# A change to a kernel

A Trainium2 kernel in Tile. Each change is traced through the code before it is run; then its result is given, and at the end why.

## The inputs

From the reference program:

~~~python
kernel_name = 'mk_flamingo_gated_d2_seqx_r4_c6ae40'
~~~

The reference program's inputs, by name, type and shape:

~~~text
x: float32 [16, 128, 512]
ctx_512: float32 [16, 128, 128]
g_xattn: float32 [2]
g_ffn: float32 [2]
L0_xattn_Wq: float32 [2048, 512]
L0_xattn_w_kc_q: float32 [16, 128, 384]
L0_xattn_w_kc_kv: float32 [16, 128, 128]
L0_xattn_W_qr: float32 [16, 384, 64]
L0_xattn_W_kr: float32 [16, 128, 64]
L0_xattn_Wo: float32 [512, 2048]
L0_ffn_Wr: float32 [512, 8]
L0_ffn_br: float32 [8]
L0_ffn_W1: float32 [512, 2048]
L0_ffn_b1: float32 [2048]
L0_ffn_W2: float32 [2048, 512]
L0_ffn_b2: float32 [512]
L0_ffn_A1: float32 [8, 16, 512]
L0_ffn_B1: float32 [8, 2048, 16]
L0_ffn_A2: float32 [8, 16, 2048]
L0_ffn_B2: float32 [8, 512, 16]
L1_xattn_Wq: float32 [512, 512]
L1_xattn_Wkv_expand: float32 [1024, 128]
L1_xattn_Wout: float32 [512, 512]
L1_ffn_U: float32 [8, 512, 64]
L1_ffn_V: float32 [8, 64, 512]
L1_ffn_W1: float32 [512, 512]
L1_ffn_b1: float32 [512]
L1_ffn_W2: float32 [512, 8]
L1_ffn_b2: float32 [8]
~~~

## The kernel

This version passes the check below. Parts that the changes do not touch are left out, as marked.

~~~python
from contextlib import ExitStack
import concourse.bass as bass
import concourse.tile as tile
from concourse import mybir
from concourse.bass import ts
from concourse.masks import make_causal_mask, make_identity
from concourse._compat import with_exitstack
F32 = mybir.dt.float32
AF = mybir.ActivationFunctionType
ALU = mybir.AluOpType
AX = mybir.AxisListType
PSUM = bass.MemoryType.PSUM
P = 128
NB = 16
D = 512
ND = D // P
GB = 4
NG = NB // GB
GT = GB * P
H = 16
NPAIR = H // 2
R = 64
QC = 3
FF = 2048
NF = FF // P
E = 8
ER = 16
LORA_SCALE = 2.0
HD = 32
# ... lines 30 to 32 left out
AHEAD = 2
# ... lines 34 to 37 left out
def kernel_body(
    ctx: ExitStack,
    tc: tile.TileContext,
    x, kvc, g_x, g_f,
    wq, wcqT, wqr, wckv, woT, wkr, sin_t, cos_t,
# ... lines 43 to 46 left out
):
    nc = tc.nc
    const = ctx.enter_context(tc.tile_pool(name="const", bufs=1))
    xp = ctx.enter_context(tc.tile_pool(name="xp", bufs=1))
    wp = ctx.enter_context(tc.tile_pool(name="wp", bufs=1))
    lnp = ctx.enter_context(tc.tile_pool(name="lnp", bufs=2))
    ps_mm = ctx.enter_context(tc.tile_pool(name="ps_mm", bufs=4, space=PSUM))
    ps_tr = ctx.enter_context(tc.tile_pool(name="ps_tr", bufs=2, space=PSUM))
    ps_acc = ctx.enter_context(tc.tile_pool(name="ps_acc", bufs=2, space=PSUM))
    def mm_tile(name):
        return ps_mm.tile([P, 512], F32, tag="mm", name=name)
    def tr_tile(name):
        return ps_tr.tile([P, 512], F32, tag="tr", name=name)
    def acc_tile(name):
        return ps_acc.tile([P, 512], F32, tag="acc", name=name)
    flip = [0]
    def evacuate(dst, src):
        flip[0] ^= 1
        if flip[0]:
            nc.vector.tensor_copy(dst, src)
        else:
            nc.scalar.copy(dst, src)
    ident = const.tile([P, P], F32, name="ident")
    make_identity(nc, ident)
    mv1 = const.tile([P, NB, 2], F32, name="mv1")
    rstd1 = const.tile([P, NB], F32, name="rstd1")
    eps_t = const.tile([P, 1], F32, name="eps_t")
    nc.gpsimd.memset(eps_t, EPS)
# ... lines 75 to 90 stand in the diff
    bias2_sb = const.tile([P, D], F32, name="bias2_sb")
    mw2_sb = const.tile([P, ND, K2], F32, name="mw2_sb")
    mb1_sb = const.tile([P, ND], F32, name="mb1_sb")
    mb2_sb = const.tile([P, K2], F32, name="mb2_sb")
    def layernorm_T(layer, g):
        n = f"{layer}_{g}"
        xnT = lnp.tile([P, ND, GT], F32, tag="xnT", name=f"xnT_{n}", bufs=1)
# ... lines 98 to 104 stand in the diff
        nc.vector.reciprocal(rstd, rstd)
# ... lines 106 to 112 stand in the diff
            for c in range(ND):
                nc.tensor.transpose(tr[:, ts(c, P)], xn[:, ts(c, P)], ident)
            evacuate(xnT[:, :, ts(i, P)], tr.rearrange("p (c t) -> p c t", t=P))
        return xnT
    ordered = [False]
    def matmul(*args, **kw):
        ins = nc.tensor.matmul(*args, **kw)
        if ordered[0]:
            tc.keep_in_program_order(ins)
    def transpose(*args):
        ins = nc.tensor.transpose(*args)
        if ordered[0]:
            tc.keep_in_program_order(ins)
    def send(dst, src):
        ins = nc.sync.dma_start(out=dst, in_=src)
        if ordered[0]:
            tc.keep_in_program_order(ins)
    def residual(b, ps, gate):
        nc.vector.scalar_tensor_tensor(xt[b], ps, gate, xt[b], ALU.mult, ALU.add)
    def exp_normalised(small, src, dst, n):
# ... lines 133 to 137 left out
        for i in range(4):
            nc.scalar.activation(
                dst[:, ts(i, P)], src[:, ts(i, P)], AF.Exp,
                bias=nmx[:, i : i + 1], accum_out=den[:, i : i + 1],
            )
        rden = small.tile([P, 4], F32, tag="rden", name=f"rden_{n}")
        nc.vector.reciprocal(rden, den)
        d3 = dst.rearrange("p (i l) -> p i l", l=P)
        nc.gpsimd.tensor_tensor(
            d3, d3, rden.unsqueeze(2).to_broadcast([P, 4, P]), ALU.mult
# ... lines 148 to 155 stand in the diff
    def measure(g):
        q = Group()
        q.g = g
        q.mv = lnp.tile([P, GB, 2], F32, tag="mv", name=f"mv_f0_{g}")
        for i in range(GB):
            st = lnp.tile([P, 6], F32, tag="st", name=f"st_f0_{g}_{i}")
            nc.vector.bn_stats(st, xt[g * GB + i])
            nc.vector.bn_aggr(q.mv[:, i, :], st)
        q.rstd = lnp.tile([P, GB], F32, tag="rstd", name=f"rstd_f0_{g}")
        nc.scalar.activation(q.rstd, q.mv[:, :, 1], AF.Sqrt, bias=eps_t)
        nc.vector.reciprocal(q.rstd, q.rstd)
        return q
    def blocks(q, xb, behind=None):
        q.xb = xb
        for i in range(GB):
            xn = lnp.tile([P, D], F32, tag="xn", name=f"xn_f0_{q.g}_{i}")
            nc.vector.tensor_scalar(
                xn, xt[q.g * GB + i], q.mv[:, i, 0:1], q.rstd[:, i : i + 1],
                ALU.subtract, ALU.mult,
            )
            turned = nc.vector.transpose(
                xb[:, :, i, :], xn.rearrange("p (c t) -> p c t", t=P)
            )
            if behind is not None:
                tc.add_manual_dep(
                    turned.ins, behind.ins.name,
# ... lines 182 to 185 left out
    def turn_blocks(q):
        q.xnT = lnp.tile([P, ND, GT], F32, tag="xnT", name=f"xnT_f0_{q.g}", bufs=1)
        whole = q.xnT.rearrange("p c (i t) -> p (c i) t", i=GB)
        mine = q.xb.rearrange("p c i t -> p (c i) t")
        for t in range(NK):
            for k in range(NK):
                send(whole[ts(k, BK), :, ts(t, BK)], mine[ts(t, BK), :, ts(k, BK)])
    def route(q):
        g, xnT = q.g, q.xnT
        r_ps = mm_tile(f"r_ps{g}")
        for i in range(GB):
            for c in range(ND):
                matmul(
                    r_ps[:, ts(i, E)], xnT[:, c, ts(i, P)], wr_sb[:, c, :],
                    start=(c == 0), stop=(c == ND - 1),
                )
        def small(name, w=E):
            shape = [P, GB, w] if w > 1 else [P, GB]
            return bp.tile(shape, F32, tag=name, name=f"{name}_{g}")
# ... lines 205 to 207 left out
        nc.vector.tensor_tensor(
            pr, r_ps[:, : GB * E].rearrange("p (i e) -> p i e", e=E),
            br_sb.unsqueeze(1).to_broadcast([P, GB, E]), ALU.add,
# ... lines 211 to 216 left out
        nc.vector.tensor_reduce(tot, pr, AX.X, ALU.add)
        nc.vector.reciprocal(tot, tot)
        nc.vector.tensor_tensor(pr, pr, per_token(tot), ALU.mult)
        w_k = []
        trio = bp.tile([P, 3, GB, E], F32, tag="trio", name=f"trio_{g}")
        for k in range(2):
# ... lines 223 to 226 left out
            nc.vector.tensor_tensor(
                sel, sel, order.unsqueeze(1).to_broadcast([P, GB, E]), ALU.mult
            )
            first = small(f"first{k}", 1)
            nc.vector.tensor_reduce(first, sel, AX.X, ALU.max)
            nc.vector.tensor_tensor(sel, sel, per_token(first), ALU.is_equal)
            if k == 0:
                nc.vector.scalar_tensor_tensor(pr, sel, -4.0, pr, ALU.mult, ALU.add)
            w_k.append(w)
        ratio, q.first, q.both = small("ratio", 1), small("gw0", 1), small("gws", 1)
        nc.vector.reciprocal(ratio, w_k[0])
        nc.vector.tensor_tensor(ratio, ratio, w_k[1], ALU.mult)
        nc.vector.tensor_tensor(q.both, w_k[0], w_k[1], ALU.add)
        nc.vector.tensor_scalar(q.both, q.both, gate_f[0], None, ALU.mult)
        nc.vector.tensor_scalar(q.first, w_k[0], gate_f[0], None, ALU.mult)
        nc.vector.tensor_copy(trio[:, 2], per_token(ratio))
        rows = bp.tile([P, 3 * GB * E], F32, tag="rows", name=f"rows_{g}")
        nc.vector.transpose(rows, trio.rearrange("p w i e -> p (w i e)"))
        q.chosen = wd.tile([3, GB, E, P], F32, name=f"chosen_{g}")
        by_row = q.chosen.rearrange("w i e t -> (i e) w t")
        for t in range(NK):
            send(
                by_row[:, :, ts(t, BK)],
                rows[ts(t, BK)].rearrange("p (w t) -> p w t", w=3),
            )
    def send_chosen(q):
        selT = fh.tile([P, 3, GT], F32, tag="selT", name=f"selT_{q.g}")
        flat = selT.rearrange("p w (i t) -> p (w i) t", i=GB)
        for e in range(E):
            row = q.chosen[:, :, e, :].rearrange("w i t -> (w i) t")
            send(flat[ts(e, ER)], row.partition_broadcast(ER))
        q.selT = [selT[:, w] for w in range(3)]
        q.ratioT = q.selT[2]
    def quarter_tokens(q):
        g, xnT = q.g, q.xnT
        b11, b12 = xnT[:, :2, lo], xnT[:, :2, hi]
        b21, b22 = xnT[:, 2:, lo], xnT[:, 2:, hi]
        sides = fh.tile([P, 4, 2, half], F32, tag="T", name=f"T_{g}")
        t_1, t_2, t_3, t_4 = [sides[:, n] for n in range(4)]
        nc.vector.tensor_tensor(t_1, b12, b11, ALU.subtract)
        nc.vector.tensor_tensor(t_2, b22, t_1, ALU.subtract)
        nc.gpsimd.tensor_tensor(t_3, b22, b12, ALU.subtract)
        nc.vector.tensor_tensor(t_4, b21, t_2, ALU.subtract)
        q.rhs = [b11, b21, t_4, t_1, t_2, t_3, b22]
    with tc.tile_pool(name="a0", bufs=2) as ap, tc.tile_pool(name="a0s", bufs=3) as sp:
        cos_sb = ap.tile([P, P], F32, name="cos_sb", bufs=1)
# ... lines 273 to 279 stand in the diff
            rot = ap.tile([P, GB, P], F32, tag="e", name=f"rot_{g}", bufs=3)
            half = P // 2
            cos_b = cos_sb.unsqueeze(1).to_broadcast([P, GB, P])
            nc.gpsimd.tensor_tensor(kvr, kv, cos_b, ALU.mult)
            for lo, hi in ((0, half), (half, 0)):
                nc.gpsimd.tensor_tensor(
                    rot[:, :, lo : lo + half], kv[:, :, hi : hi + half],
                    sin_sb[:, lo : lo + half].unsqueeze(1).to_broadcast([P, GB, half]),
                    ALU.mult,
                )
            nc.gpsimd.tensor_tensor(
                kvr[:, :, :half], kvr[:, :, :half], rot[:, :, :half], ALU.subtract
            )
            nc.gpsimd.tensor_tensor(
# ... lines 294 to 346 stand in the diff
                wq_p = fp.tile([P, 2, D], F32, tag="wq", name=f"wq_{p}")
                wcq_p = fp.tile([P, 2, QC, P], F32, tag="wcq", name=f"wcq_{p}")
                wqr_p = fp.tile([P, 2, QC, R], F32, tag="wqr", name=f"wqr_{p}")
                hs = slice(2 * p, 2 * p + 2)
                nc.sync.dma_start(
# ... lines 352 to 357 left out
                    out=wq_p,
                    in_=wq[2 * p * P : (2 * p + 2) * P, :].rearrange("(h p) d -> p h d", p=P),
                )
                loaded.append((wq_p, wcq_p, wqr_p))
            load_pair(0)
# ... lines 363 to 370 stand in the diff
            nc.scalar.activation(gates, gates, AF.Tanh)
            def fold_first(p):
                _, wcq_p, wqr_p = loaded[p]
                m_sb = fp.tile([P, 2, R], F32, tag="m", name=f"m_{p}")
                for j in range(2):
# ... lines 376 to 383 left out
            def fold_second(p, m_sb):
                wq_p = loaded[p][0]
                for j in range(2):
# ... lines 387 to 392 left out
                    nc.scalar.copy(
                        fq[:, :, ts(2 * p + j, R)],
# ... lines 395 to 399 left out
            kvr_0 = rope(0, kv_0)
            tr = tr_tile("kvtr_0")
            for i in range(GB):
                nc.tensor.transpose(tr[:, ts(i, P)], kvr_0[:, i, :], ident)
            kvT_0 = ap.tile([P, GT], F32, tag="kvT", name="kvT_0", bufs=1)
            evacuate(kvT_0, tr)
            for p in range(NPAIR):
                m_now = m_next
# ... lines 408 to 443 stand in the diff
            (bias1_sb, f_b1.rearrange("(c p) -> p c", p=P)),
            (bias2_sb, f_b2.partition_broadcast(P)),
            (mw2_sb, m_w2.rearrange("(c p) e -> p c e", p=P)),
            (mb1_sb, m_b1.rearrange("(c p) -> p c", p=P)),
            (mb2_sb, m_b2.partition_broadcast(P)),
        ):
            nc.sync.dma_start(out=t, in_=src)
        def latents(g):
            tr = acc_tile(f"kvtr_{g}")
            for i in range(GB):
                transpose(tr[:, ts(i, P)], roped[g][:, i, :], ident)
            kvT = ap.tile([P, GT], F32, tag="kvT", name=f"kvT_{g}", bufs=1)
# ... lines 456 to 472 stand in the diff
            eTs[b] = rp.tile([P, H, P], F32, tag="eT", name=f"eT_{b}")
            for t in range(4):
                e = ap.tile([P, 4 * P], F32, tag="e", name=f"e_{b}_{t}", bufs=3)
                exp_normalised(sp, scores[t], e, f"a0_{b}_{t}")
                nc.vector.transpose(
                    eb[:, 4 * t : 4 * t + 4, :], e.rearrange("p (n l) -> p n l", l=P)
                )
            ebs[b] = eb
        def carry(b):
            for q in range(NK):
                for k in range(NK):
# ... lines 484 to 490 stand in the diff
                    c_ps, roped[g][0][:, i, :],
# ... lines 492 to 514 stand in the diff
                near, far = ts(u, P), ts(u + NF // 2, P)
                for n, (half, cols) in enumerate(((0, near), (1, near), (1, far), (0, far))):
                    rows = slice(half * 2 * P, (half + 1) * 2 * P)
                    send(q[:, n], f_w1[rows, cols].rearrange("(c p) f -> p c f", p=P))
            else:
                for n in range(2):
                    rows = slice((u - NF // 2 + n * NF // 2) * P, (u - NF // 2 + n * NF // 2 + 1) * P)
                    send(
                        q[:, 2 * n : 2 * n + 2],
                        f_w2[rows].rearrange("p (h c f) -> p h c f", h=2, c=2),
                    )
            sums = op.tile([P, 4, 2, P], F32, tag="wo", name=f"sums_{u}")
            return q, sums
        def sum_quarters(u, q, sums):
            a, b, c, d = [q[:, n] for n in range(4)]
            if u < NF // 2:
                parts = ((d, c, ALU.add), (sums[:, 0], a, ALU.subtract),
                         (a, d, ALU.subtract), (b, sums[:, 1], ALU.subtract))
            else:
                parts = ((b, a, ALU.subtract), (d, sums[:, 0], ALU.subtract),
                         (d, b, ALU.subtract), (c, sums[:, 1], ALU.subtract))
            for n, (x0, x1, what) in enumerate(parts):
                nc.gpsimd.tensor_tensor(sums[:, n], x0, x1, what)
        def keep_quarters(u, q, sums):
            if u < NF // 2:
                send(w1_kept[u][:, :3], q[:, :3])
                send(w1_kept[u][:, 3:], sums)
            else:
                c = u - NF // 2
                flat = sums.rearrange("p n c f -> p n (c f)")
                for n in range(4):
                    send(w2_kept[n][:, c, :], flat[:, n])
        w1_kept = [wd.tile([P, 7, 2, P], F32, name=f"w1_{u}") for u in range(NF // 2)]
        w2_kept = [wd.tile([P, NF // 2, D // 2], F32, name=f"w2_{n}") for n in range(4)]
# ... lines 549 to 593 stand in the diff
                up_pools = ExitStack()
                fh = up_pools.enter_context(tc.tile_pool(name="f0h", bufs=1, side="right"))
                a1_sb = wf.tile([P, ND, E * ER], F32, name="a1_sb")
                b1_sb = wf.tile([P, FF], F32, name="b1_sb")
                a2_sb = wf.tile([P, NF, E * ER], F32, name="a2_sb")
                send(a1_sb, f_a1T.rearrange("(c p) r -> p c r", p=P))
                ring1 = wp.tile([P, 2, FF], F32, tag="w16", name="ring1")
                for m in range(2):
                    load_up(0, m)
                send(b1_sb, f_b1T)
# ... lines 604 to 634 stand in the diff
    b2_sb = fp.tile([P, D], F32, name="b2_sb")
    send(b2_sb, f_b2T)
    akv_sb = wp.tile([P, 2 * D], F32, tag="w4", name="akv_sb")
    send(akv_sb, a_wkvT)
    ring2 = wp.tile([P, 4, NF // 2, D // 2], F32, tag="w32a", name="ring2")
    s3 = ring2[:, 3]
    b2_d = fp.tile([P, D // 2], F32, name="b2_d")
    nc.vector.tensor_tensor(b2_d, b2_sb[:, : D // 2], b2_sb[:, D // 2 :], ALU.subtract)
    downs = []
    def load_down():
        n = len(downs)
        if n == 7 * NG:
            return
        w = ring2[:, n % 3]
        downs.append(w)
        near, far = f_w2[: FF // 2], f_w2[FF // 2 :]
        src = (
            near[:, lo], w2_kept[1], far[:, lo], w2_kept[2], w2_kept[0], far[:, hi],
# ... lines 653 to 656 left out
        send(w, src)
    for _ in range(3):
        load_down()
    def moments1(b):
        st = lnp.tile([P, 6], F32, tag="st", name=f"st_a1_{b}")
        nc.vector.bn_stats(st, xt[b])
        nc.vector.bn_aggr(mv1[:, b, :], st)
# ... lines 664 to 666 left out
    def spread(q):
        g = q.g
        t_ps = tr_tile(f"t_ps{g}")
        for c in range(ND):
            matmul(
                t_ps, a1_sb[:, c, :], q.xnT[:, c, :], start=(c == 0), stop=(c == ND - 1)
            )
        q.t1 = []
        for k in range(2):
            t = fh.tile([P, GT], F32, tag=f"t1_{k}", name=f"t1_{g}_{k}")
            nc.vector.scalar_tensor_tensor(
                t, t_ps, LORA_SCALE, q.selT[k], ALU.mult, ALU.mult
            )
            q.t1.append(t)
    def up_pair(q, m):
        g = q.g
        w = ups.pop((g, m))
        far = m + NF // 2
        bias, bias_f = bias1_sb[:, m : m + 1], bias1_sb[:, far : far + 1]
        ps = [tr_tile(f"hs_ps{g}_{m}_{n}") for n in range(2)]
        ps += [mm_tile(f"ht_ps{g}_{m}_{n}") for n in range(2)]
        def product(bank, cols, n):
            dst = ps[bank][:, cols]
            for c in range(2):
                matmul(dst, w[:, n, c, :], q.rhs[n][:, c, :], start=c == 0, stop=c == 1)
            return dst
# ... lines 693 to 713 left out
    def adapt_pair(q, m, bases):
        g = q.g
        if m == 0:
            q.near = fp.tile([P, NF // 2, 2, half], F32, tag="near", name=f"near_{g}")
            q.far = fp.tile([P, NF // 2, 2, half], F32, tag="far", name=f"far_{g}")
            q.s2 = fp.tile([P, NF // 2, half], F32, tag="s2", name=f"s2_{g}")
# ... lines 720 to 732 left out
        a11, a21, a22 = q.near[:, m, 0], q.near[:, m, 1], q.far[:, m, 1]
# ... lines 734 to 755 left out
    def down(q, n):
# ... lines 757 to 762 left out
        y_ps = (acc_tile if n else mm_tile)(f"fy_ps{g}_{n}")
        for i in range(2):
            dst = y_ps[:, ts(i, half)]
# ... lines 766 to 773 left out
        if n == 2:
            a12 = q.far[:, :, 0]
            nc.gpsimd.tensor_tensor(a12, a12, q.s2, ALU.subtract)
        targets = (
# ... lines 778 to 780 left out
        for i in range(2):
            for h, cols in targets:
                t = 2 * h + i
                dst = xt[g * GB + t][:, cols]
# ... lines 785 to 796 left out
    near = [False]
    def drain(dst, src):
# ... lines 799 to 802 left out
    def turned(layer, b, xn, dst):
        tr = tr_tile(f"xtr_{layer}_{b}")
        for c in range(ND):
            transpose(tr[:, ts(c, P)], xn[:, ts(c, P)], ident)
        drain(dst[:, :, ts(b % GB, P)], tr.rearrange("p (c t) -> p c t", t=P))
    kv, kvT, xa, ks, qs = {}, {}, {}, {}, {}
    def load_latents(g):
        kv[g] = le.tile([P, GB, P], F32, tag="kv", name=f"kv1_{g}", bufs=1)
        send(kv[g], kvc[g * GB : (g + 1) * GB].rearrange("b l d -> l b d"))
    def latents(g):
        tr = tr_tile(f"kv1tr_{g}")
        for i in range(GB):
            transpose(tr[:, ts(i, P)], kv[g][:, i, :], ident)
        kvT[g] = le.tile([P, GT], F32, tag="kvT", name=f"kv1T_{g}")
        drain(kvT[g], tr)
        if g + 1 < NG:
            load_latents(g + 1)
    def keys(g, c):
        k_ps = tr_tile(f"k1_ps{g}_{c}")
        matmul(k_ps, akv_sb[:, ts(c, P)], kvT[g], start=True, stop=True)
        k_c = le.tile([P, GT], F32, tag=f"k{c}", name=f"k1_{g}_{c}", bufs=1)
        drain(k_c, k_ps)
# ... lines 825 to 829 left out
    def standard(xb, g, mv, rstd, layer):
        wide = xb.rearrange("p (c i) t -> p c i t", c=ND)
        for i in range(GB):
            b = g * GB + i
            xn = lnp.tile([P, D], F32, tag="xn", name=f"xn_{layer}_{b}")
# ... lines 835 to 839 left out
        xa[g] = lnp.tile([P, ND, GT], F32, tag="xnT", name=f"xnT_a1_{g}", bufs=1)
        turn_all(xa[g].rearrange("p c (i t) -> p (c i) t", i=GB), xb)
    def queries(g, c):
        q_ps = tr_tile(f"q1_ps{g}_{c}")
# ... lines 844 to 849 left out
        drain(q_c, q_ps)
        qs.setdefault(g, []).append(q_c)
    vs, eTs, ebs, oTs = {}, {}, {}, {}
    def score(b):
        g, i = divmod(b, GB)
        v_ps = tr_tile(f"v1_ps{b}")
        matmul(
            v_ps, kvT[g][:, ts(i, P)], akv_sb[:, D:], start=True, stop=True
        )
        vs[b] = le.tile([P, D], F32, tag="v", name=f"v1_{b}", bufs=AHEAD + 1)
        nc.scalar.copy(vs[b], v_ps)
        scores = [mm_tile(f"s1_ps{b}_{j}") for j in range(4)]
        for jp in range(2):
            for c in range(ND):
                for j in (2 * jp, 2 * jp + 1):
                    rows = slice(j * HD, (j + 1) * HD)
                    matmul(
                        scores[j][:, ts(c, P)],
                        qs[g][c][rows, ts(i, P)], ks[g][c][rows, ts(i, P)],
                        start=True, stop=True,
                    )
        ebs[b] = eb
        for j in range(4):
            e = le.tile([P, 4 * P], F32, tag="e", name=f"e1_{b}_{j}", bufs=4)
            nc.vector.scalar_tensor_tensor(
                e.rearrange("p (c l) -> p c l", l=P),
                scores[j].rearrange("p (c l) -> p c l", l=P),
                scale, causal_b, ALU.mult, ALU.add,
            )
            exp_normalised(ls, e, e, f"a1_{b}_{j}")
            nc.vector.transpose(
                ebs[b][:, 4 * j : 4 * j + 4, :], e.rearrange("p (c l) -> p c l", l=P)
            )
    def carry(b):
        eTs[b] = late[:, 0] if b % 2 else eT_even
        for q in range(NK):
            for k in range(q + 1):
                send(eTs[b][ts(k, BK), :, ts(q, BK)], ebs[b][ts(q, BK), :, ts(k, BK)])
    def values(b):
        o_ps = acc_tile(f"o1_ps{b}")
# ... lines 890 to 899 left out
    def project(b):
        y_ps = acc_tile(f"y1_ps{b}")
        for c in range(ND):
            matmul(
                y_ps, oTs[b][:, ts(c, P)], aqo_sb[:, ND + c, :],
                start=(c == 0), stop=(c == ND - 1),
            )
        residual(b, y_ps, gate_x[1])
        st = lnp.tile([P, 6], F32, tag="st", name=f"st_f1_{b}")
        nc.vector.bn_stats(st, xt[b])
        nc.vector.bn_aggr(mvf[:, b, :], st)
# ... lines 911 to 941 left out
    def shares(g):
# ... lines 943 to 962 left out
        rows = ls.tile([P, GB * K2], F32, tag="rows", name=f"rows_{g}", bufs=1)
# ... lines 964 to 982 left out
    def mixture(b):
        g, i = divmod(b, GB)
        y_ps = acc_tile(f"my_ps{b}")
# ... lines 986 to 1030 left out
    for g in range(NG):
        last = g == NG - 1
        held = None
# ... lines 1034 to 1043 left out
        if last:
            deviations1(slice(0, g * GB))
            aqo_sb = wp.tile([P, 2 * ND, D], F32, tag="w16", name="aqo_sb")
            for n, w in enumerate((a_wqT, a_woT)):
                send(aqo_sb[:, n * ND : (n + 1) * ND, :], w.rearrange("(c p) d -> p c d", p=P))
        else:
# ... lines 1050 to 1052 left out
            turn_blocks(nxt)
        down(q, 0)
        adapt(q, NF // 2 - 1, held)
        bias_out(q)
        second_ranks(q)
        if last:
            break
        for n in range(1, 7):
# ... lines 1061 to 1064 left out
            elif n == 3:
                send_chosen(nxt)
            elif n == 6:
# ... lines 1068 to 1070 left out
    wf_pool.__exit__(None, None, None)
    le = ctx.enter_context(tc.tile_pool(name="l1e", bufs=2, side="right"))
    ls = ctx.enter_context(tc.tile_pool(name="l1s", bufs=3, side="right"))
# ... lines 1074 to 1076 left out
    mvf = ls.tile([P, NB, 2], F32, tag="mvf", name="mvf", bufs=1)
    rstdf = ls.tile([P, NB], F32, tag="rstdf", name="rstdf", bufs=1)
    blocks1 = [
        le.tile([P, H, P], F32, tag=tag, name=f"xb_a1_{g}", bufs=1)
        for g, tag in enumerate(("eb", "eT"))
# ... lines 1082 to 1090 left out
    latents(0)
# ... lines 1092 to 1094 left out
    eb = le.tile([P, H, P], F32, tag="eb", name="eb1", bufs=1)
    eT_even = le.tile([P, H, P], F32, tag="eT", name="eT1", bufs=1)
    nc.gpsimd.memset(eT_even, 0.0)
    score(0)
    for n in range(3, 5):
        down(q, n)
    carry(0)
    score(1)
# ... lines 1103 to 1109 stand in the diff
    nc.gpsimd.memset(late[:, 0], 0.0)
    carry(1)
    for n, w in enumerate((m_w1, m_vT, m_uT)):
        send(mw_sb[:, n * ND : (n + 1) * ND, :], w.rearrange("(c p) d -> p c d", p=P))
    standard(late[:, 1], 2, mv1, rstd1, "a1")
    for s in range(AHEAD, NB + AHEAD):
        b = s - AHEAD
        first, second, third = (0, 18, 14) if s < GB + AHEAD else (14, 28, 20)
        values(b)
        turn = s < NB and s % GB == 0
        if turn:
            latents(s // GB)
        take(s, first)
        if turn:
# ... lines 1124 to 1131 left out
        if s < NB:
            score(s)
            near[0] = True
        take(s + 0.5, second)
        near[0] = False
        project(b)
        take(s + 0.5, third)
        if s == AHEAD:
            for b1 in range(NB - GB, NB):
                moments1(b1)
            deviations1(slice(NB - GB, NB))
        if s == 6:
            standard(late[:, 1], 3, mv1, rstd1, "a1")
        elif s == 3:
# ... lines 1146 to 1148 left out
        if s < NB:
            carry(s)
        store(2)
    owed[0] = 0
    take(NB + AHEAD, 1000)
    ffn_tokens(NG - 1)
    for _, unit in hiddens(NG - 1):
        unit()
    for _, unit in all_ranks(NG - 1):
        unit()
    for g in (NG - 2, NG - 1):
        for _, unit in mixtures(g, 2 * (NG - 1 - g), 4):
# ... lines 1161 to 1166 left out
        np.float32(10000.0), np.arange(0, P, 2, dtype=np.float32) / np.float32(P)
# ... lines 1168 to 1172 left out
def kernel(**inputs):
# ... lines 1174 to 1213 left out
    for name, v in arrays.items():
        v = np.ascontiguousarray(v)
        sent[f"in_{name}"] = v
        aps.append(
            nc.dram_tensor(
# ... lines 1219 to 1221 left out
    aps.append(nc.dram_tensor("out_0", (NB, P, D), F32, kind="ExternalOutput").ap())
# ... lines 1223 to 1226 left out
~~~

## The check

Each version is built for the chip and then run in the instruction-level simulator with its race detector on. The run must end, and the outputs must be finite and agree with the reference within bounds. A version can fail by a data race, a semaphore race, a deadlock, NaN or inf, wrong values, a read of memory that it has not written, or a refusal by the build. The simulator fills memory that was never written with NaN and refuses most reads of bytes that still belong to an earlier tile. Tile gives a tile its slot at its first write; tiles of one tag take their slots in the order in which the code first writes them, while other ready work may be reordered; a deadlock over slots is found when the kernel is built.

## Change 1, to the kernel above

~~~diff
--- before.py
+++ after.py
@@ -75,16 +75,22 @@
     order = const.tile([P, E], F32, name="order")
     for e in range(E):
         nc.gpsimd.memset(order[:, e : e + 1], float(E - e))
-    xt = []
-    for b in range(NB):
-        t = xp.tile([P, D], F32, tag=f"x{b}", name=f"x{b}")
-        xt.append(t)
+    KEPT = NB // 2
+    xs, xt = [None] * NB, [None] * NB
+    def place(n):
+        return (n + KEPT) % NB
+    def room(n):
+        xs[n] = xp.tile([P, D], F32, tag=f"x{n % KEPT}", name=f"x{place(n)}")
+        if n >= KEPT:
+            xt[place(n)] = xs[n]
+    for n in range(KEPT):
+        room(n)
     gates = const.tile([P, 4], F32, name="gates")
     gate_x = [gates[:, i : i + 1] for i in range(2)]
     gate_f = [gates[:, 2 + i : 3 + i] for i in range(2)]
     wkr_sb = wp.tile([P, H * R], F32, tag="w4", name="wkr_sb")
     fq = wp.tile([P, ND, H * R], F32, tag="w16", name="fq")
-    fo = wp.tile([P, H, D], F32, tag="w32a", name="fo")
+    fo_sums = wp.tile([P, 4, NPAIR, D // 2], F32, tag="w32a", name="fo_sums")
     wr_sb = const.tile([P, ND, E], F32, name="wr_sb")
     br_sb = const.tile([P, E], F32, name="br_sb")
     bias1_sb = const.tile([P, NF], F32, name="bias1_sb")
@@ -98,7 +104,7 @@
         mv = lnp.tile([P, GB, 2], F32, tag="mv", name=f"mv_{n}")
         for i in range(GB):
             st = lnp.tile([P, 6], F32, tag="st", name=f"st_{n}_{i}")
-            nc.vector.bn_stats(st, xt[g * GB + i])
+            nc.vector.bn_stats(st, xs[g * GB + i])
             nc.vector.bn_aggr(mv[:, i, :], st)
         rstd = lnp.tile([P, GB], F32, tag="rstd", name=f"rstd_{n}")
         nc.scalar.activation(rstd, mv[:, :, 1], AF.Sqrt, bias=eps_t)
@@ -106,7 +112,7 @@
         for i in range(GB):
             xn = lnp.tile([P, D], F32, tag="xn", name=f"xn_{n}_{i}")
             nc.vector.tensor_scalar(
-                xn, xt[g * GB + i], mv[:, i, 0:1], rstd[:, i : i + 1],
+                xn, xs[g * GB + i], mv[:, i, 0:1], rstd[:, i : i + 1],
                 ALU.subtract, ALU.mult,
             )
             tr = tr_tile(f"xtr_{n}_{i}")
@@ -148,8 +154,7 @@
         )
     half = GT // 2
     lo, hi = slice(0, half), slice(half, GT)
-    bp_pool = tc.tile_pool(name="f0b", bufs=1)
-    bp = bp_pool.__enter__()
+    bp = ctx.enter_context(tc.tile_pool(name="f0b", bufs=1))
     wd = ctx.enter_context(tc.tile_pool(name="wd", bufs=1, space=bass.MemoryType.DRAM))
     class Group:
         pass
@@ -273,7 +278,8 @@
         sin_sb = ap.tile([P, P], F32, name="sin_sb", bufs=1)
         def load_kv(g):
             kv = ap.tile([P, GB, P], F32, tag="kv", name=f"kv_{g}", bufs=1)
-            send(kv, kvc[g * GB : (g + 1) * GB].rearrange("b l d -> l b d"))
+            b = place(g * GB)
+            send(kv, kvc[b : b + GB].rearrange("b l d -> l b d"))
             return kv
         def rope(g, kv):
             kvr = ap.tile([P, GB, P], F32, tag="kvr", name=f"kvr_{g}")
@@ -294,53 +300,66 @@
                 kvr[:, :, half:], kvr[:, :, half:], rot[:, :, half:], ALU.add
             )
             return kvr
-        def key(g, p, kvT):
-            k_ps = tr_tile(f"k_ps{g}_{p}")
-            matmul(k_ps, wkr_sb[:, ts(p, P)], kvT, start=True, stop=True)
-            k_p = ap.tile([P, GT], F32, tag=f"k{p}", name=f"k_{g}_{p}", bufs=1)
-            evacuate(k_p, k_ps)
-            return k_p
-        def query(g, p, xnT):
-            q_ps = tr_tile(f"q_ps{g}_{p}")
+        def key(v, p, kvT, homes):
+            n = kvT.shape[1]
+            k_ps = tr_tile(f"k_ps{v}_{p}")
+            matmul(k_ps[:, :n], wkr_sb[:, ts(p, P)], kvT, start=True, stop=True)
+            for i, home in enumerate(homes):
+                evacuate(home, k_ps[:, ts(i, 2 * P)])
+        def query(v, p, xnT, homes):
+            n = xnT.shape[2]
+            q_ps = tr_tile(f"q_ps{v}_{p}")
             for c in range(ND):
                 matmul(
-                    q_ps, fq[:, c, ts(p, P)], xnT[:, c, :],
+                    q_ps[:, :n], fq[:, c, ts(p, P)], xnT[:, c, :],
                     start=(c == 0), stop=(c == ND - 1),
                 )
-            q_p = ap.tile([P, GT], F32, tag=f"q{p}", name=f"q_{g}_{p}", bufs=1)
-            evacuate(q_p, q_ps)
-            return q_p
+            for i, home in enumerate(homes):
+                evacuate(home, q_ps[:, ts(i, 2 * P)])
+        def homes(what, v):
+            return [
+                ap.tile([P, 2 * P], F32, tag=f"{what}{p}", name=f"{what}_{v}_{p}", bufs=1)
+                for p in range(NPAIR)
+            ]
         normal, xns, turned = {}, {}, {}
-        def deviations(g):
-            mv = lnp.tile([P, GB, 2], F32, tag="mv", name=f"mv_a0_{g}")
-            for i in range(GB):
-                st = lnp.tile([P, 6], F32, tag="st", name=f"st_a0_{g}_{i}")
-                tc.keep_in_program_order(nc.vector.bn_stats(st, xt[g * GB + i]))
+        def deviations(v):
+            mv = lnp.tile([P, 2, 2], F32, tag="mv", name=f"mv_a0_{v}")
+            for i in range(2):
+                st = lnp.tile([P, 6], F32, tag="st", name=f"st_a0_{v}_{i}")
+                tc.keep_in_program_order(nc.vector.bn_stats(st, xs[2 * v + i]))
                 nc.vector.bn_aggr(mv[:, i, :], st)
-            rstd = lnp.tile([P, GB], F32, tag="rstd", name=f"rstd_a0_{g}")
+            rstd = lnp.tile([P, 2], F32, tag="rstd", name=f"rstd_a0_{v}")
             nc.scalar.activation(rstd, mv[:, :, 1], AF.Sqrt, bias=eps_t)
             nc.vector.reciprocal(rstd, rstd)
-            normal[g] = mv, rstd
-        def normalise(g, i):
-            mv, rstd = normal[g]
-            xn = xns[g, i] = lnp.tile([P, D], F32, tag="xn", name=f"xn_a0_{g}_{i}")
-            nc.vector.tensor_scalar(
-                xn, xt[g * GB + i], mv[:, i, 0:1], rstd[:, i : i + 1],
-                ALU.subtract, ALU.mult,
-            )
-        def turn(g, i):
-            xn = xns.pop((g, i))
-            if i == 0:
+            normal[v] = mv, rstd
+        def normalise(v):
+            mv, rstd = normal[v]
+            xns[v] = []
+            for i in range(2):
+                xn = lnp.tile([P, D], F32, tag="xn", name=f"xn_a0_{v}_{i}")
+                nc.vector.tensor_scalar(
+                    xn, xs[2 * v + i], mv[:, i, 0:1], rstd[:, i : i + 1],
+                    ALU.subtract, ALU.mult,
+                )
+                xns[v].append(xn)
+        def turn(v):
+            g, h = divmod(v, 2)
+            if h == 0:
                 turned[g] = lnp.tile([P, ND, GT], F32, tag="xnT", name=f"xnT_a0_{g}", bufs=1)
-            xnT = turned[g]
-            tr = acc_tile(f"xtr_a0_{g}_{i}")
-            for c in range(ND):
-                transpose(tr[:, ts(c, P)], xn[:, ts(c, P)], ident)
-            evacuate(xnT[:, :, ts(i, P)], tr.rearrange("p (c t) -> p c t", t=P))
+            for i, xn in enumerate(xns.pop(v)):
+                tr = acc_tile(f"xtr_a0_{v}_{i}")
+                for c in range(ND):
+                    transpose(tr[:, ts(c, P)], xn[:, ts(c, P)], ident)
+                evacuate(
+                    turned[g][:, :, ts(2 * h + i, P)], tr.rearrange("p (c t) -> p c t", t=P)
+                )
         kvr_0 = kvT_0 = xnT_0 = None
-        k_0, q_0 = [], []
+        k_r, q_r = {0: homes("k", 0)}, {0: homes("q", 0)}
+        for kept, tag in ((k_r, "ca"), (q_r, "cb")):
+            t = ap.tile([P, NPAIR, 2 * P], F32, tag=tag, name=f"{tag}_kq", bufs=1)
+            kept[1] = [t[:, p, :] for p in range(NPAIR)]
         right_pools = ExitStack()
-        op = right_pools.enter_context(tc.tile_pool(name="foldo", bufs=4, side="right"))
+        op = right_pools.enter_context(tc.tile_pool(name="foldo", bufs=3, side="right"))
         with tc.tile_pool(name="fold", bufs=3, side="right") as fp:
             loaded = []
             def load_pair(p):
@@ -363,8 +382,8 @@
             kv_0 = load_kv(0)
             nc.scalar.dma_start(out=cos_sb, in_=cos_t)
             nc.scalar.dma_start(out=sin_sb, in_=sin_t)
-            for b in range(GB):
-                nc.scalar.dma_start(out=xt[b], in_=x[b])
+            for n in range(GB):
+                nc.scalar.dma_start(out=xs[n], in_=x[place(n)])
             nc.scalar.dma_start(out=wkr_sb, in_=wkr)
             nc.scalar.dma_start(out=gates[:, 0:2], in_=g_x.partition_broadcast(P))
             nc.scalar.dma_start(out=gates[:, 2:4], in_=g_f.partition_broadcast(P))
@@ -408,36 +427,43 @@
                 if p + 3 < NPAIR:
                     load_pair(p + 3)
                 if p + 4 == NPAIR:
-                    for b in range(GB, NB):
-                        nc.sync.dma_start(out=xt[b], in_=x[b])
+                    for n in range(GB, KEPT):
+                        nc.sync.dma_start(out=xs[n], in_=x[place(n)])
                 if p + 1 < NPAIR:
                     m_next = fold_first(p + 1)
                 fold_second(p, m_now)
-                k_0.append(key(0, p, kvT_0))
+                key(0, p, kvT_0, [k_r[v][p] for v in range(2)])
                 if p == 0:
                     xnT_0 = layernorm_T("a0", 0)
-                q_0.append(query(0, p, xnT_0))
+                query(0, p, xnT_0, [q_r[v][p] for v in range(2)])
                 if p == NPAIR - 2:
-                    deviations(1)
-                    for i in range(2):
-                        normalise(1, i)
+                    deviations(2)
+                    normalise(2)
         rp = right_pools.enter_context(tc.tile_pool(name="a0r", bufs=2, side="right"))
+        wckv_all = ap.tile([P, H, P], F32, tag="s", name="wckv_all", bufs=1)
+        fo_raw = ap.tile([P, 3, NPAIR, D // 2], F32, name="fo_raw", bufs=1)
         def load_outward(p):
-            wckv_p = ap.tile([P, 4 * P], F32, tag=f"c{p % 4}", name=f"wckv_{p}", bufs=1)
-            wckv_p = wckv_p[:, : 2 * P].rearrange("p (h d) -> p h d", h=2)
-            send(wckv_p, wckv[2 * p : 2 * p + 2].rearrange("h k d -> k h d"))
             wo_p = op.tile([P, 2, D], F32, tag="wo", name=f"wo_{p}")
-            send(
-                wo_p,
-                woT[2 * p * P : (2 * p + 2) * P, :].rearrange("(h p) d -> p h d", p=P),
-            )
-            return wckv_p, wo_p
-        def fold_outward(p, wckv_p, wo_p):
             for j in range(2):
-                o_ps = tr_tile(f"o_ps{p}_{j}")
-                matmul(o_ps, wckv_p[:, j, :], wo_p[:, j, :], start=True, stop=True)
-                evacuate(fo[:, 2 * p + j, :], o_ps)
-        outward = [load_outward(p) for p in range(4)]
+                send(wo_p[:, j, :], woT[(p + 8 * j) * P : (p + 8 * j + 1) * P, :])
+            return wo_p
+        def fold_outward(p, wo_p):
+            near, far = [tr_tile(f"o_ps{p}_{j}") for j in range(2)]
+            for j, o_ps in enumerate((near, far)):
+                matmul(o_ps, wckv_all[:, p + 8 * j, :], wo_p[:, j, :], start=True, stop=True)
+            w11, w21, w22 = [fo_raw[:, n, p, :] for n in range(3)]
+            t_1, t_2, t_3, t_4 = [fo_sums[:, n, p, :] for n in range(4)]
+            nc.scalar.copy(w11, near[:, : D // 2])
+            nc.scalar.copy(
+                fo_raw[:, 1:, p, :], far.rearrange("p (h d) -> p h d", h=2)
+            )
+            w12 = near[:, D // 2 :]
+            nc.vector.tensor_tensor(t_1, w12, w11, ALU.subtract)
+            nc.vector.tensor_tensor(t_3, w22, w12, ALU.subtract)
+            nc.gpsimd.tensor_tensor(t_2, w22, t_1, ALU.subtract)
+            nc.gpsimd.tensor_tensor(t_4, w21, t_2, ALU.subtract)
+        send(wckv_all, wckv.rearrange("h k d -> k h d"))
+        outward = [load_outward(p) for p in range(3)]
         for t, src in (
             (wr_sb, f_wr.rearrange("(c p) e -> p c e", p=P)),
             (br_sb, f_br.partition_broadcast(P)),
@@ -456,17 +482,16 @@
             evacuate(kvT, tr)
             roped[g] = roped[g], kvT
         roped = {0: (kvr_0, kvT_0)}
-        k_r, q_r = {0: k_0}, {0: q_0}
         ebs, eTs, cxs = {}, {}, {}
         def score(b):
-            g, i = divmod(b, GB)
+            v, i = divmod(b, 2)
             scores = [mm_tile(f"s_ps{b}_{t}") for t in range(4)]
             for p in range(NPAIR):
                 for j in range(2):
                     rows = slice(j * R, (j + 1) * R)
                     matmul(
                         scores[p // 4 * 2 + j][:, ts(p % 4, P)],
-                        q_r[g][p][rows, ts(i, P)], k_r[g][p][rows, ts(i, P)],
+                        q_r[v][p][rows, ts(i, P)], k_r[v][p][rows, ts(i, P)],
                         start=True, stop=True,
                     )
             eb = rp.tile([P, H, P], F32, tag="eb", name=f"eb_{b}")
@@ -484,7 +509,8 @@
                     send(eTs[b][ts(k, BK), :, ts(q, BK)], ebs[b][ts(q, BK), :, ts(k, BK)])
         def gather(b):
             g, i = divmod(b, GB)
-            cxs[b] = []
+            tag = ("ca", "cb")[b % 2]
+            cxs[b] = ap.tile([P, 4, 4 * P], F32, tag=tag, name=f"c_{b}", bufs=1)
             for t in range(4):
                 c_ps = tr_tile(f"c_ps{b}_{t}")
                 matmul(
@@ -492,23 +518,52 @@
                     eTs[b][:, 4 * t : 4 * t + 4, :].rearrange("p n q -> p (n q)"),
                     start=True, stop=True,
                 )
-                c_sb = ap.tile([P, 4 * P], F32, tag=f"c{t}", name=f"c_{b}_{t}", bufs=1)
-                evacuate(c_sb, c_ps)
-                cxs[b].append(c_sb)
-        def project(b):
-            y_ps = acc_tile(f"y_ps{b}")
-            for t in range(4):
-                for n in range(4):
-                    h = 8 * (t // 2) + 2 * n + t % 2
-                    matmul(
-                        y_ps, cxs[b][t][:, ts(n, P)], fo[:, h, :],
-                        start=(t == 0 and n == 0), stop=(t == 3 and n == 3),
-                    )
-            residual(b, y_ps, gate_x[0])
-        def keys_and_queries(g, pairs):
-            for p in pairs:
-                k_r[g].append(key(g, p, roped[g][1]))
-                q_r[g].append(query(g, p, turned[g]))
+                evacuate(cxs[b][:, t, :], c_ps)
+        sides = {}
+        def pair_sums(v):
+            even, odd = cxs[2 * v], cxs[2 * v + 1]
+            two = ap.tile([P, 2, 2, 4 * P], F32, tag="s", name=f"s_{v}", bufs=1)
+            s2, s3 = two[:, 0], two[:, 1]
+            a11, a12, a21, a22 = even[:, :2], even[:, 2:], odd[:, :2], odd[:, 2:]
+            nc.vector.tensor_tensor(s3, a11, a21, ALU.subtract)
+            nc.vector.tensor_tensor(a21, a21, a22, ALU.add)
+            nc.gpsimd.tensor_tensor(s2, a21, a11, ALU.subtract)
+            nc.gpsimd.tensor_tensor(a12, a12, s2, ALU.subtract)
+            sides[v] = {1: s2, 3: s3, 4: a21, 5: a12, 6: a22}
+        fo_sides = {
+            0: fo_raw[:, 0], 1: fo_sums[:, 1], 2: fo_raw[:, 1], 3: fo_sums[:, 2],
+            4: fo_sums[:, 0], 5: fo_raw[:, 2], 6: fo_sums[:, 3],
+        }
+        first_half, second_half = slice(0, D // 2), slice(D // 2, D)
+        def project(v, n):
+            if n in (0, 2):
+                a = cxs[2 * v][:, n : n + 2]
+            else:
+                a = sides[v][n]
+            y_ps = acc_tile(f"y_ps{v}_{n}")[:, : D // 2]
+            for m in range(NPAIR):
+                matmul(
+                    y_ps, a[:, m % 2, ts(m // 2, P)], fo_sides[n][:, m, :],
+                    start=(m == 0), stop=(m == NPAIR - 1),
+                )
+            one, two = first_half, second_half
+            targets = (
+                ((0, one), (0, two), (1, one), (1, two)), ((0, two), (1, one), (1, two)),
+                ((0, one),), ((1, one), (1, two)), ((0, two), (1, two)), ((0, two),),
+                ((1, one),),
+            )[n]
+            for i, cols in targets:
+                dst = xs[2 * v + i][:, cols]
+                nc.vector.scalar_tensor_tensor(
+                    dst, y_ps, gate_x[0], dst, ALU.mult, ALU.add
+                )
+        def keys_and_queries(v):
+            g, h = divmod(v, 2)
+            half = slice(2 * h * P, (2 * h + 2) * P)
+            k_r[v], q_r[v] = homes("k", v), homes("q", v)
+            for p in range(NPAIR):
+                key(v, p, roped[g][1][:, half], [k_r[v][p]])
+                query(v, p, turned[g][:, :, half], [q_r[v][p]])
         def load_quarters(u):
             q = op.tile([P, 4, 2, P], F32, tag="wo", name=f"quarters_{u}")
             if u < NF // 2:
@@ -549,45 +604,58 @@
         quarters = []
         def combine_next():
             t = len(quarters)
+            if 2 <= t <= NF + 1:
+                keep_quarters(t - 2, *quarters[t - 2])
             quarters.append(load_quarters(t) if t < NF else None)
             if 1 <= t <= NF:
                 sum_quarters(t - 1, *quarters[t - 1])
-            if 2 <= t <= NF + 1:
-                keep_quarters(t - 2, *quarters[t - 2])
         def load_up(g, m):
             w = ups[g, m] = ring1[:, m % 2, : 7 * 2 * P].rearrange(
                 "p (n c f) -> p n c f", n=7, c=2
             )
             send(w, w1_kept[m])
         ups = {}
+        xk = [wd.tile([P, D], F32, name=f"xk_{n}") for n in range(KEPT)]
         ordered[0] = True
         score(0)
         for p in range(NPAIR):
-            fold_outward(p, *outward[p])
-            if p + 4 < NPAIR:
-                outward.append(load_outward(p + 4))
+            fold_outward(p, outward[p])
+            if p + 3 < NPAIR:
+                outward.append(load_outward(p + 3))
             if p == 3:
                 kv_next = load_kv(1)
                 score(1)
                 carry(0)
                 roped[1] = rope(1, kv_next)
         latents(1)
-        for i in range(2):
-            turn(1, i)
-            normalise(1, i + 2)
-        for s in range(NB + AHEAD):
-            b = s - AHEAD
-            g = s // GB + 1
-            if b >= 0:
-                gather(b)
-            if g < NG and g > 1 and s % GB == 2:
-                latents(g)
-            if g < NG and s % GB >= 2 and (g > 1 or s == 2):
-                for i in range(2):
-                    turn(g, i + 2 if g == 1 else s % GB * 2 - 4 + i)
-            if AHEAD <= s < NB:
-                score(s)
-            if s == NB + AHEAD - 1:
+        carry(1)
+        last = NB // 2
+        for u in range(1, last + 1):
+            v = u - 1
+            if u + 2 < last and u >= 2:
+                for n in (2 * u + 4, 2 * u + 5):
+                    room(n)
+                    send(xs[n], x[place(n)])
+            if u > 1:
+                gather(2 * v)
+            if u < last:
+                score(2 * u)
+            if u + 1 < last:
+                if u % 2:
+                    if u > 1:
+                        latents((u + 1) // 2)
+                turn(u + 1)
+            if u == 1:
+                keys_and_queries(2)
+                score(3)
+                gather(0)
+            project(v, 0)
+            project(v, 2)
+            if u == last - 1:
+                turn_blocks(first)
+            gather(2 * v + 1)
+            pair_sums(v)
+            if u == last:
                 right_pools.close()
                 wf_pool = tc.tile_pool(name="wf", bufs=1, side="right")
                 wf = wf_pool.__enter__()
@@ -604,31 +672,39 @@
                 send(a2_sb, f_a2T.rearrange("(c p) r -> p c r", p=P))
                 send_chosen(first)
                 quarter_tokens(first)
-            if s == NB - 3:
-                turn_blocks(first)
-            if b >= 0:
-                project(b)
-            if 0 < s < NB:
-                carry(s)
-            for _ in range(0 if s < AHEAD else 2 if s % GB < 2 else 1):
+            project(v, 6)
+            if u < last:
+                carry(2 * u)
+                if u > 1:
+                    score(2 * u + 1)
+            for n in (3, 4, 1, 5):
+                project(v, n)
+            if u < last:
+                carry(2 * u + 1)
+            if v < KEPT // 2:
+                for n in (2 * v, 2 * v + 1):
+                    send(xk[n], xs[n])
+            for _ in range(3 if u < last - 1 else 0):
                 combine_next()
-            if g < NG and (g > 1 or s % GB == 3):
-                if s % GB in (1, 2):
-                    if s % GB == 1:
-                        roped[g] = rope(g, kv_next)
-                        deviations(g)
-                    for i in range(2):
-                        normalise(g, s % GB * 2 - 2 + i)
-                elif s % GB == 0:
-                    kv_next = load_kv(g)
-                elif s % GB == 3:
-                    k_r[g], q_r[g] = [], []
-                    keys_and_queries(g, range(NPAIR))
-            if s == NB - 4:
+            if u % 2 == 0 and u + 2 < last:
+                roped[u // 2 + 1] = rope(u // 2 + 1, kv_next)
+            elif u + 3 < last:
+                kv_next = load_kv((u + 3) // 2)
+            if u + 2 < last:
+                deviations(u + 2)
+                normalise(u + 2)
+            if 1 < u and u + 1 < last:
+                keys_and_queries(u + 1)
+            if u == last - 2:
                 first = measure(0)
                 blocks(first, wp.tile([P, ND, GB, P], F32, tag="w16", name="xb_f0_0"))
-            elif s == NB - 2:
+            elif u == last - 1:
                 route(first)
+    xq = ctx.enter_context(tc.tile_pool(name="xq", bufs=1))
+    for n in range(KEPT):
+        b = place(n)
+        xt[b] = xq.tile([P, D], F32, name=f"x{b}")
+        send(xt[b], xk[n])
     fp_pool = tc.tile_pool(name="f0", bufs=1)
     fp = fp_pool.__enter__()
     tp = up_pools.enter_context(tc.tile_pool(name="f0t", bufs=8, side="right"))
@@ -1103,7 +1179,6 @@
     for n in range(5, 7):
         down(q, n)
     fp_pool.__exit__(None, None, None)
-    bp_pool.__exit__(None, None, None)
     ap = ctx.enter_context(tc.tile_pool(name="l1", bufs=2))
     mw_sb = ap.tile([P, 3 * ND, D], F32, name="mw_sb", bufs=1)
     late = wp.tile([P, 4, H, P], F32, tag="w32a", name="late")
~~~

### Trace

1. Hunks in order.
- `xp`: 8 tags `x{n % 8}`, bufs=1; `xs[n]` holds batch `place(n)`.
- `fo` becomes `fo_sums` [P,4,8,256], tag `w32a`.
- `layernorm_T` reads `xs`.
- `bp` moves to `ctx`.
- `load_kv` indexes by `place`.
- `key`/`query` write 256-wide homes (`k{p}`, `q{p}`, `ca`, `cb`); `deviations`, `normalise` and `turn` work on pairs; `foldo` bufs 4 to 3.
- x loads cover `xs[0..7]`; the fold loop fills pairs 0 and 1.
- `wckv_all` (tag `s`), `fo_raw`, new `fold_outward`.
- `score` indexes by pair; `gather` writes `ca`/`cb`.
- `pair_sums`, seven-product `project`, `keys_and_queries(v)`.
- `combine_next` keeps before loading.
- New loop u=1..8, spill to `xk`, pool `xq`; the `bp_pool` exit is removed.

2. Can `xs[n]`, n≥8, get its slot? `send(xk[n], xs[n])` runs for v=0..3 at the end of u=1..4. `room` runs at u=2 (8, 9), u=3 (10, 11), through u=5 (14, 15), each one trip after the spill of n−8. `deviations(u + 2)` reads `xs[6:8]` at u=1, `xs[8:10]` at u=2 and `xs[14:16]` at u=5, all loaded earlier. `measure(0)` at u=6 reads `xt[0..3]` = `xs[8..11]`, projected at u=5 and u=6. `xt[8..15]` come back from `xk[0..7]`, matching `place(0..7)`. `load_kv` uses batches 8, 12, 0, 4, the same as `xs`.

3. Tags `ca`, `cb`, `k`, `q`. `ca_kq` and `cb_kq` are read by `score(2)` and `score(3)`. At u=1 `score(3)` stands before `gather(0)`, which takes `ca`. `keys_and_queries(2)` follows `score(1)`, the last reader of pair 0. Later `keys_and_queries(u + 1)` follows `score(2 * u + 1)`. `gather(2 * v)` needs `c_{2v-2}`, last read by `project(v-1, 5)` a trip earlier. Tag `s` passes from `wckv_all` (done at p=7) to `s_0`. No writer precedes the reader it depends on.

4. `eb`/`eT`, two slots each. Order: score 0, 1; carry 0, 1; score 2, 3; gather 0, 1; carry 2, 3. At u=2: gather 2, score 4, gather 3, carry 4, score 5, carry 5. At u=7 carry 14 and 15; at u=8 gather 14 and 15, then `right_pools.close()`. Each `eb` follows the carry of b−2, each `eT` the gather of b−2.

5. Latents and norms. `load_kv` runs at u=1 (g=2) and u=3 (g=3), `rope` at u=2 and u=4, `latents` at u=3 and u=5. `rope(2)` reuses the slot of `kvr_0`, last read by `gather(3)` earlier in u=2; `rope(3)` follows `gather(7)`. Both `xn` slots from `normalise(u + 2)` drain in `turn` on the next trip. `turned[2]` at u=3 follows `keys_and_queries(3)`. At u=6 `keys_and_queries(7)` releases `fq` and `turned[3]` ahead of `xb_f0_0` (`w16`) and `turn_blocks(first)`.

6. `wo` with three slots. t=0 writes q0. t=1 writes q1 and sums0, three live. t=2 keeps 0, freeing two, then writes q2 and sums1. Calls: 3 for each u=1..6, 18 = NF+2, so the last keep is unit 15, before `load_up(0, m)` at u=8.

7. Values. The old map `h = 8 * (t // 2) + 2 * n + t % 2` with t%2=m%2, n=m//2 gives head m for `even[:, :2]` and m+8 for `even[:, 2:]`, matching `near` and `far`. T1=W12−W11, T2=W22−T1, T3=W22−W12, T4=W21−T2. S3=A11−A21, S1=A21+A22, S2=S1−A11, S4=A12−S2.
- C11 gets n=0, 2: A11W11+A12W21.
- C12 gets n=0, 1, 4, 5. Coefficient of A11: W11−T2+W22 = W12. A12: W22. A21: T2+T1−W22 = 0, likewise A22.
- C21 gets 0, 1, 3, 6. A11: W11−T2+T3 = 0. A21: T2−T3 = W11. A22: T2+T4 = W21.
- C22 gets 0, 1, 3, 4. A11: 0. A21: T2−T3+T1 = W12. A22: T2+T1 = W22.
`project(v, 2)` reads A12 before `pair_sums` overwrites it. The algebra is exact up to fp32 rounding.

8. Operands. `t_1` and `t_3` each take one PSUM input, the limit for VectorE in the Trainium skill, "PSUM — Partial Sum Buffer". GpSimd's `t_2`, `t_4`, `s2`, `a12` touch SBUF only, from partition 0. ScalarE and VectorE both read `near`, and both halves of `k_ps`; these are one tile each, and Tile serialises two engines on a bank of one tile. Each `y_ps` has one group with `start=(m == 0)`.

9. Tags and pools. `xq` tiles carry a name and no tag, and eight must live together; the named tiles of `const`, also a bufs=1 pool, need the same and hold different data. `bp`, `xq`, `f0` nest in stack order on the left. The names `x8`..`x15` occur in both `xp` and `xq`; the Trainium skill does not say how that is treated.

10. Space while `a0r` is open, bytes per partition, 32-byte padding. Growth: `a0` from 40960 (k, q, c) to 65536, `xp` −16384, `foldo` −4096, net +4096.
- `const` without `mw2_sb`, `mb2_sb`: 3104.
- `xp` 16384; `wp` 4096+16384+32768 = 53248; `lnp` 8192+4096+192 = 12480.
- `a0`: 1024+2048+4096+6144+2048+65536 = 80896.
- `foldo` 12288; `a0r` 32768.
- `a0s`: `nmx`, `den`, `rden`, 288.
- `f0b` printed: `trio` 384, `rows` 384, `pr` 128, eight 32-byte tags (`tot`, two `w`, two `first`, `ratio`, `gw0`, `gws`) 256, total 1152.
The sum is 212608. The Trainium skill, "SBUF — State Buffer", gives 224 KiB less 16 KiB, about 212,800, leaving about 200. `K2` and some small tags are in lines left out. The printed lines do not exceed the limit.

11. Other phases. With `fold` open: 9216×3 = 27648 replaces 32768, smaller. At u=8: left side 167552, `wf` 18432, printed `f0h` tags 6144+8192+4096, total 204416, some 8 KiB free; further tags are left out. In layer 1 `f0b` stays open, about 1.2 KiB more, and the total cannot be formed.

12. Weighing. No slot cycle, unwritten read or wrong product follows from the printed lines. The main open fault is a refusal for space, possible but not shown, with about 200 bytes of margin. The riskiest new access is `gather(0)` writing tag `ca` over the pair-1 keys, closed by `score(3)` standing before `gather(0)` under `if u == 1:`. The version is expected to pass, with a build refusal the likeliest alternative.

Verdict before the run: it passes the check (chance of passing: 60 in 100).

### Result

The version passed the check.

## Why change 1 passed

A near version deadlocked:

~~~text
DeadlockException: Deadlock detected!
Tile quarters_2_1288 (needed by I-1289, InstDMACopy from kernel.py::133) is waiting for a slot of tag 'wo' of pool 'foldo' (bufs=3); all of that tag's slots are held by quarters_0_1272, quarters_1_1278, sums_0_1277.
If the tiles on a line above must be live at the same time, raise bufs= for their tag or give some of them another tag.
  line 1298, in kernel: with tile.TileContext(nc) as tc:
~~~

From that version to this one:

~~~diff
--- before.py
+++ after.py
@@ -605,9 +605,9 @@
         def combine_next():
             t = len(quarters)
+            if 2 <= t <= NF + 1:
+                keep_quarters(t - 2, *quarters[t - 2])
             quarters.append(load_quarters(t) if t < NF else None)
             if 1 <= t <= NF:
                 sum_quarters(t - 1, *quarters[t - 1])
-            if 2 <= t <= NF + 1:
-                keep_quarters(t - 2, *quarters[t - 2])
         def load_up(g, m):
             w = ups[g, m] = ring1[:, m % 2, : 7 * 2 * P].rearrange(
~~~

The tightest place is tag `wo` of `foldo`, cut from bufs=4 to bufs=3. The rule comes from the message and the code: a tile needs a free slot at its first write, and a slot returns only after its tile's last access, for these tiles a read. Since `ordered[0] = True`, every `send` stays in program order.

At t=0 `quarters_0` is written; at t=1 `quarters_1` and `sums_0`. All three slots are then held. The last readers of `quarters_0` and `sums_0` are the sends in `keep_quarters`; `quarters_1` waits for `sum_quarters(1, ...)`, which needs a slot for `sums_1`.

In the near version `load_quarters(2)` stood ahead of `keep_quarters(0, ...)`. Its DMA, I-1289, is a `send`, since `load_quarters` writes its tile only through `send`; it waited for a slot that only the sends ordered behind it could free. The message names that state: `quarters_2_1288` waiting, slots held by `quarters_0_1272`, `quarters_1_1278`, `sums_0_1277`.

This version moves `keep_quarters(t - 2, *quarters[t - 2])` ahead of the load. Two slots return, and `quarters_2` and `sums_1` take them; each later t up to 9 repeats the pattern.

The kernel before the change has the near version's order and passes because of bufs=4: `quarters_2` took the fourth slot, the keep's sends followed, and `sums_1`, written by GpSimd outside the ordered sends, waited for them. A run on the chip: not run.

The trace in hindsight. Step 6 decided it: "t=2 keeps 0, freeing two, then writes q2 and sums1" is the step at which the near version, with the load ahead of the keep, deadlocked. Step 12 named `gather(0)` on `ca` as riskiest; the near run points at `wo` instead.

The sums 212608 and 204416 recount correctly.

Steps 10 and 11 rested on left-out lines (`K2`, small tags); step 9 rested on a likeness to the named tiles of `const`. The pass settles these for build and simulator: the space fits, and the repeated names `x8`..`x15` and untagged `xq` tiles are accepted.

To carry over. When a change lowers `bufs` on a tag whose loads and releasing sends are kept in program order, count the live tiles at each first write and check that the releasing send stands before the load that needs the slot.
